# A change to a kernel

A Trainium2 kernel in raw Bass. Each change is traced through the code before it is run; then its result is given, and at the end why.

## The inputs

The reference program's inputs, by name, type and shape:

~~~text
L0_attn_a_x: float32 [1, 2048, 128]
L0_attn_a_Wq: float32 [128, 128]
L0_attn_a_Wk: float32 [128, 128]
L0_attn_a_Wv: float32 [128, 128]
L0_attn_b_Wq: float32 [128, 128]
L0_attn_b_bq: float32 [128]
L0_attn_b_Wk: float32 [128, 128]
L0_attn_b_bk: float32 [128]
L0_attn_b_Wv: float32 [128, 128]
L0_attn_b_bv: float32 [128]
L0_attn_b_Wp: float32 [128, 128]
L0_attn_b_bp: float32 [128]
L0_ffn_Wr: float32 [128, 8]
L0_ffn_br: float32 [8]
L0_ffn_W1: float32 [8, 128, 512]
L0_ffn_b1: float32 [8, 512]
L0_ffn_W2: float32 [8, 512, 128]
L0_ffn_b2: float32 [8, 128]
L1_attn_a_in_proj_w: float32 [512, 128]
L1_attn_a_conv_w: float32 [256, 1, 4]
L1_attn_a_conv_b: float32 [256]
L1_attn_a_x_proj_w: float32 [64, 256]
L1_attn_a_dt_proj_w: float32 [256, 64]
L1_attn_a_dt_proj_b: float32 [256]
L1_attn_a_A_log: float32 [256]
L1_attn_a_D: float32 [256]
L1_attn_a_out_proj_w: float32 [128, 256]
L1_attn_b_W_DQ: float32 [128, 32]
L1_attn_b_b_DQ: float32 [32]
L1_attn_b_W_UQ: float32 [32, 1024]
L1_attn_b_b_UQ: float32 [1024]
L1_attn_b_W_DKV: float32 [128, 32]
L1_attn_b_b_DKV: float32 [32]
L1_attn_b_W_UK: float32 [32, 1024]
L1_attn_b_b_UK: float32 [1024]
L1_attn_b_W_UV: float32 [32, 1024]
L1_attn_b_b_UV: float32 [1024]
L1_attn_b_W_QR: float32 [32, 256]
L1_attn_b_b_QR: float32 [256]
L1_attn_b_W_KR: float32 [128, 32]
L1_attn_b_b_KR: float32 [32]
L1_attn_b_W_O: float32 [1024, 128]
L1_attn_b_b_O: float32 [128]
L1_ffn_kernel: float32 [128, 128]
L1_ffn_bias: float32 [128]
L1_ffn_a: float32 [128, 16]
L1_ffn_b: float32 [16, 128]
L2_attn_a_W_in: float32 [128, 512]
L2_attn_a_conv_w: float32 [256, 1, 3]
L2_attn_a_conv_b: float32 [256]
L2_attn_a_W_B: float32 [256, 16]
L2_attn_a_W_C: float32 [256, 16]
L2_attn_a_A: float32 [16]
L2_attn_a_D: float32 [256]
L2_attn_a_W_out: float32 [256, 128]
L2_attn_b_wq: float32 [16, 128, 8]
L2_attn_b_bq: float32 [16, 1, 8]
L2_attn_b_wk: float32 [16, 128, 8]
L2_attn_b_bk: float32 [16, 1, 8]
L2_attn_b_wv: float32 [16, 128, 8]
L2_attn_b_bv: float32 [16, 1, 8]
L2_attn_b_wo: float32 [128, 128]
L2_attn_b_bo: float32 [128]
L2_ffn_wi: float32 [512, 128]
L2_ffn_bi: float32 [512]
L2_ffn_wo: float32 [128, 512]
L2_ffn_bo: float32 [128]
L2_ffn_lora_A: float32 [8, 16, 128]
L2_ffn_lora_B: float32 [8, 512, 16]
L2_ffn_gate_w: float32 [8, 128]
L2_ffn_gate_b: float32 [8]
L3_attn_a_Wq: float32 [128, 128]
L3_attn_a_Wk: float32 [128, 128]
L3_attn_a_Wv: float32 [128, 128]
L3_attn_a_Wkl: float32 [128, 128]
L3_attn_a_Wvl: float32 [128, 128]
L3_attn_a_haar_Wk: float32 [4, 8, 8]
L3_attn_a_haar_Wv: float32 [4, 8, 8]
L3_attn_a_haar_scale: float32 [4]
L3_attn_a_Wg: float32 [128, 256]
L3_attn_a_bg: float32 [128]
L3_attn_a_Wgo: float32 [1, 128]
L3_attn_a_bgo: float32 [1]
L3_attn_a_Wo: float32 [128, 128]
L3_attn_a_bo: float32 [128]
L3_attn_b_w_qkv: float32 [128, 384]
L3_attn_b_w_out: float32 [128, 128]
L3_attn_b_b_out: float32 [128]
L3_attn_b_mask_logits: float32 [5]
L3_ffn_gate_w: float32 [128, 8]
L3_ffn_gate_b: float32 [8]
L3_ffn_w1: float32 [8, 128, 512]
L3_ffn_b1: float32 [8, 512]
L3_ffn_w2: float32 [8, 512, 128]
L3_ffn_b2: float32 [8, 128]
~~~

## The kernel

This version passes the check below. Parts that the changes do not touch are left out, as marked.

~~~python
from contextlib import ExitStack
import numpy as np
import concourse.bass as bass
from concourse import mybir
F32 = mybir.dt.float32
BF16 = mybir.dt.bfloat16
ACT = mybir.ActivationFunctionType
ALU = mybir.AluOpType
AX = mybir.AxisListType
P = 128
T = 2048
D = 128
NT = T // P
CW = 512
NC = T // CW
TPC = CW // P
# ... lines 17 to 39 left out
    def sb(self, name, shape, dt=F32):
        return self.stack.enter_context(self.nc.sbuf_tensor(f"{self.name}_{name}", shape, dt))
# ... lines 42 to 47 left out
    def __init__(self, rows, rest, jobs, Vt, Wv, bv=None, turned=None, task=None):
        self.rows, self.rest, self.jobs, self.turned, self.Vt, self.Wv, self.bv, self.task = rows, rest, jobs, turned, Vt, Wv, bv, task
def residual_and_norm(g, pairs=None, bias=None, routed=False, first=False, jobs=(), jobs_ready=None, tables_in=None, heads=None, router=None, tokens=None):
# ... lines 51 to 53 left out
    with Stage(g, "norm") as st:
# ... lines 55 to 61 left out
        XB = 2 if tokens is None else NC
# ... lines 63 to 108 left out
        def first_part(act, n):
            if heads.turned is not None:
                act.wait_ge(turned, n + 1)
                act.activation(part(0, n), of(heads.rest, n), ACT.Identity).then_inc(first_done, 1)
# ... lines 113 to 116 left out
        def less_first(dve, n):
            dve.wait_ge(first_done, n + 1)
            rest = of(heads.rest, n)
            if heads.turned is not None:
                dve.tensor_tensor(rest, rest, part(0, n), ALU.subtract).then_inc(first_less, 1)
# ... lines 122 to 128 left out
        def second_part(act, n):
            act.wait_ge(on_dve if heads.turned is None else first_less, n + 1)
            act.activation(part(1, n), of(heads.rest, n), ACT.Identity).then_inc(second_done, 1)
        def less_second(dve, n):
            dve.wait_ge(second_done, n + 1)
            rest = of(heads.rest, n)
            dve.tensor_tensor(rest, rest, part(1, n), ALU.subtract).then_inc(second_less, 1)
# ... lines 136 to 139 left out
        with nc.Block() as block:
# ... lines 141 to 300 left out
            def _(pool):
# ... lines 302 to 312 left out
                def turn(n):
                    pool.wait_ge(on_dve, 2 * n + 2)
                    pool.tensor_tensor(of(heads.rest, n), of(heads.rest, n), of(heads.turned, n), ALU.add).then_inc(turned, 1)
                def third_part(n):
                    pool.wait_ge(second_less, n + 1)
                    pool.tensor_copy(part(2, n), of(heads.rest, n)).then_inc(third_done, 1)
# ... lines 319 to 495 left out
E_N = 8
# ... lines 497 to 499 left out
def split3(ch, dve, parts, value, rest):
    ch.link(dve.tensor_copy(parts[0], value))
    ch.link(dve.tensor_tensor(rest, value, parts[0], ALU.subtract))
    ch.link(dve.tensor_copy(parts[1], rest))
    ch.link(dve.tensor_tensor(rest, rest, parts[1], ALU.subtract))
    ch.link(dve.tensor_copy(parts[2], rest))
# ... lines 506 to 526 left out
    rows = 19
# ... lines 528 to 577 left out
    at = result_rows(n)
# ... lines 579 to 584 left out
def routed_experts(g, probability, name, b2):
    nc, W, v, X = g.nc, g.W, g.logits, g.X
    tokens, results = g.scratch["tokens"], g.scratch["results"]
    S, PICKS = SLOT_TILES, 2 * NT
    QUARTERS, PARTS = 4, 3
    PQ = PICKS // QUARTERS
    WB, XB, YB, AHEAD = 3, 10, 12, 8
# ... lines 592 to 595 left out
    with Stage(g, "routed") as st:
# ... lines 597 to 608 left out
        both = st.sb("both", [P, E_N, NT], BF16)
        upto, first = st.sb("upto", [P, E_N, NT]), st.sb("first", [P, E_N, NT])
# ... lines 611 to 616 left out
        place = st.sb("place", [P, 2, PICKS])
# ... lines 618 to 653 left out
        with nc.Block() as block:
# ... lines 655 to 804 left out
            def _(dve):
# ... lines 806 to 827 left out
                dve.tensor_tensor(in_tile[:], W["slot_tiles"].unsqueeze(1).to_broadcast([P, PICKS, S]),
                                  place[:, 0, :].unsqueeze(2).to_broadcast([P, PICKS, S]), ALU.is_equal).then_inc(in_tile_ready, 1)
                for q in range(QUARTERS):
# ... lines 831 to 834 left out
                    dve.tensor_tensor(lane[:, n, :], W["lanes"].unsqueeze(1).to_broadcast([P, PQ, P]),
                                      place[:, 1, n].unsqueeze(2).to_broadcast([P, PQ, P]), ALU.is_equal).then_inc(lane_ready, 1)
# ... lines 837 to 869 left out
                if not probability:
                    dve.wait_ge(gates_made, 2)
                    dve.tensor_reduce(gates[:], gate_table[:, 0:PARTS * S].rearrange("p (a s) -> p s a", s=S), AX.X, ALU.add).then_inc(gates_ready, 1)
# ... lines 873 to 902 left out
SETS = 3
ROW = DH + 1
SCALE = 1.0 / float(np.sqrt(DH))
def exp_steps(causal):
    if causal:
        which = [[(j, c, c) for c in range(NC)] for j in range(4)]
        which += [[(4 + i, 1, 1), (4 + i, 2, 2), (4 + i, 3, 3), (12 + i, 3, 4)] for i in range(4)]
        which += [[(8 + i, 2, 2), (8 + i, 3, 3), (9 + i, 2, 5), (9 + i, 3, 4)] for i in (0, 2)]
    else:
        which = [[(j, c, c) for c in range(NC)] for j in range(NT)]
# ... lines 913 to 915 left out
        for j, c, place in tiles:
# ... lines 917 to 922 left out
def max_units(causal):
# ... lines 924 to 926 left out
    whole = [(8 + n, 0, 1024, False) for n in range(8)]
    pairs = [(whole[4 + n], diagonal[(0, 8, 1, 9)[n]]) for n in range(4)]
    pairs += [(diagonal[low + at], diagonal[9 - low + at]) for low in (2, 3, 4) for at in (0, 8)]
    units = []
    while len(units) < 24:
        if len(units) in SINGLES:
# ... lines 933 to 939 left out
class HeadRows:
# ... lines 941 to 950 left out
        self.FILLED = 16 * sets
# ... lines 952 to 963 left out
    def copy_keys(self, eng, a):
        for i, b in enumerate(self.places[1]):
            if a == b:
                eng.dma_start(self.ks[0][DH * i:DH * (i + 1), :], self.k[a][0:DH, :]).then_inc(self.rows_in[0], 16)
# ... lines 968 to 985 left out
    n, at = 3 - a, (0, 3, 5)[a] * DH
# ... lines 987 to 989 left out
    n, at = 3 - a, (0, 3, 5)[a] * DH
# ... lines 991 to 994 left out
    rows = slice(h * DH, (h + 1) * DH)
# ... lines 996 to 1003 left out
def head_loop(g, Vt, attnT, rows, causal):
    nc = g.nc
    groups, S = exp_steps(causal)
# ... lines 1007 to 1009 left out
    units = max_units(causal)
    U = len(units)
    SB, PS = 3, 12
    AHEAD = 7 if causal else 8
# ... lines 1014 to 1025 left out
    with Stage(g, "heads") as st:
# ... lines 1027 to 1038 left out
        m, mrest = st.sb("m", [P, NT]), st.sb("mrest", [P, NT])
        mparts = st.sb("mparts", [P, 3, NT], BF16)
        mT = [st.sb(f"mT{i}", [3 * NT, P], BF16) for i in range(2)]
        m_in = [st.sem(f"m_in{i}") for i in range(SETS)]
# ... lines 1043 to 1062 left out
        with nc.Block() as block:
# ... lines 1064 to 1077 left out
            def _(sp):
# ... lines 1079 to 1090 left out
                def put_maxima(sp, h):
                    sp.wait_ge(ex_done, turned(h) + 1)
                    sp.dma_start(qs[h % SETS][TWICE:SUM_ROWS, :], mT[h % 2][:]).then_inc(m_in[h % SETS], 16)
# ... lines 1094 to 1099 left out
                sp.wait_ge(rows.filled, rows.FILLED)
# ... lines 1101 to 1123 left out
            def _(pe):
                def max_pass(xs):
# ... lines 1126 to 1140 left out
                    for x in xs:
                        _i, _half, w, diag = units[x % U]
                        if diag:
                            pe.matmul(mps[x % 2][:, w - P:w], g.ident_bf[:], g.mask_q[:], start=False, stop=True).then_inc(mx_ready, 1)
                def turn_max(h):
# ... lines 1146 to 1149 left out
                    pe.transpose(sps[e % SB][:, 0:P // 2].bitcast(BF16)[0:3 * NT, :], mparts[:].rearrange("p a t -> p (a t)"),
                                 g.ident_bf[:]).then_inc(sc_ready, 1)
                def scores(h, n, j, c, off, _place):
                    e = entry(h, n)
                    if n == 0:
                        pe.wait_ge(m_in[h % SETS], m_there(h))
# ... lines 1156 to 1161 left out
                    for low in range(0, P if diag else 0, QUAD):
                        ins = pe.matmul(sps[e % SB][low:low + QUAD, 0:P], g.ident_bf[:, low:low + QUAD], g.mask_k[:], start=False, stop=True,
                                        tile_position=(0, low))
                    ins.then_inc(sc_ready, 1)
                def product(h, s):
# ... lines 1167 to 1174 left out
                    for n, j, c, off, place in groups[s]:
                        row = 32 * (c if place < NC else place - NC)
                        p = pslot[(h * S + n) % PS][:, 0:CW - off]
                        if causal and (s == 0 or place >= NC):
# ... lines 1179 to 1186 left out
                while x < U + FIRST // 2:
# ... lines 1188 to 1190 left out
                while x < U + FIRST:
# ... lines 1192 to 1194 left out
                for h in range(HEADS):
                    for s, group in enumerate(groups):
                        for tile_of in group:
                            n = tile_of[0]
                            scores(h, *tile_of)
                            while x < due(h, n):
                                both = causal and x % U not in SINGLES
# ... lines 1202 to 1207 left out
                        late.append((h * S + group[-1][0], (h, s)))
                for _n, which in late:
                    product(*which)
                pe.wait_ge(inverted, 1)
                pe.wait_ge(spread_in, 16)
                pe.wait_ge(mx_taken, HEADS * U)
# ... lines 1214 to 1217 left out
            def _(act):
                def copy_max(h):
                    e = turned(h)
                    act.wait_ge(sc_ready, e + 1)
                    if h >= 2:
                        act.wait_ge(m_in[(h - 2) % SETS], m_there(h - 2))
                    act.activation(mT[h % 2][:], sps[e % SB][:, 0:P // 2].bitcast(BF16)[0:3 * NT, :], ACT.Identity).then_inc(ex_done, 1)
# ... lines 1225 to 1236 left out
                act.dma_start(qs[0][TWICE:SUM_ROWS, :], mT[0][:]).then_inc(m_in[0], 16)
# ... lines 1238 to 1253 left out
            def _(dve):
                def join_max(h):
                    dve.wait_ge(mx_taken, U * (h + 1))
# ... lines 1257 to 1265 left out
                for x in range(HEADS * U):
                    h, u = divmod(x, U)
                    i, half, w, _d = units[u]
# ... lines 1269 to 1294 left out
        rows = HeadRows(mem.enter_context(Stage(g, "head_rows")), SETS, TWICE, g.minus[0:3, :], True)
# ... lines 1296 to 1301 left out
        head_loop(g, Vt, attnT, rows, causal=False)
# ... lines 1303 to 1307 left out
        rows = HeadRows(mem.enter_context(Stage(g, "head_rows")), SETS, TWICE, g.minus[0:3, :], True)
# ... lines 1309 to 1326 left out
        head_loop(g, Vt, attnT, rows, causal=True)
# ... lines 1328 to 1333 left out
        rows = HeadRows(mem.enter_context(Stage(g, "head_rows")), SETS, TWICE, g.minus[0:3, :], True)
# ... lines 1335 to 1373 left out
        head_loop(g, Vt, attnT, rows, causal=False)
# ... lines 1375 to 1400 left out
        both = st.sb("both", [P, 2, DI])
# ... lines 1402 to 1729 left out
def lora_experts(g):
    nc, nT, yT, W, ready = g.nc, g.nT, g.yT, g.W, g.loaded["L2f"]
    BANKS, UNITS = 4, NC * NF
    with ExitStack() as stages:
# ... lines 1734 to 1737 left out
        st = stages.enter_context(Stage(g, "lora"))
# ... lines 1739 to 1748 left out
        with nc.Block() as block:
            @block.tensor
            def _(pe):
# ... lines 1752 to 1767 left out
                def first(u):
# ... lines 1769 to 1789 left out
                for u in range(UNITS):
# ... lines 1791 to 1794 left out
                    first(u)
# ... lines 1796 to 1807 left out
            def _(act):
# ... lines 1809 to 1811 left out
                def relu(u, which, there, done):
# ... lines 1813 to 1816 left out
                    act.activation(hr[which][u % 2][:], hps[u % BANKS][:], ACT.Relu, bias=W["L2f_bi"][:, f:f + 1]).then_inc(done, 1)
# ... lines 1818 to 1826 left out
            def _(dve):
                out = Chain(dve, o_ready)
                def masked(c, which):
                    dve.wait_ge(e_ready, 2 * c + which + 1)
                    dve.tensor_tensor(am[which][:, chunk(c)], aT[:, chunk(c)], eps[:], ALU.mult).then_inc(am_ready, 1)
# ... lines 1832 to 1851 left out
MLA_H, DC, DK = 8, 32, 128
MLA_SCALE = 1.0 / float(np.sqrt(DK + DC))
KC = 2 * DC
TRIPLE = 3 * DC
def latent_attention(g):
    nc, W, ready, nT = g.nc, g.W, g.loaded["L1b"], g.nT
    with Stage(g, "mla_mem") as mem:
        keys = mem.sb("keys", [P, T])
# ... lines 1860 to 1865 left out
        with Stage(g, "mla_loop_mem") as lm:
# ... lines 1867 to 1870 left out
            q_side = [lm.sb(f"q_side{i}", [P, CW], BF16) for i in range(2)]
            minus = lm.sb("minus", [P, P], BF16)
            residual_and_norm(g, *g.pending, jobs=[Job(keys, [(W["L1b_Wk2"], nT)], W["L1b_bk2"]),
                                                   Job(cq, [(W["L1b_Wq"], nT)], W["L1b_bq"])], jobs_ready=ready)
            with Stage(g, "mla_prep") as st:
                vps = st.ps("vps", [P, NT, DC])
                gps = st.ps("gps", [P, MLA_H, DC + 1])
# ... lines 1878 to 1883 left out
                def copies(rows, source):
                    return [(maps[rows, :, :].rearrange("p h (r a) -> p h r a", r=4), source[:, :, 0:DC].unsqueeze(2).to_broadcast([DC, MLA_H, 4, DC])),
                            (tilt[rows, :], source[:, :, DC])]
                with nc.Block() as block:
                    @block.tensor
                    def _(pe):
                        uq, uk, uv, wo = (W[f"L1b_{n}"].rearrange("p (h j) -> p h j", h=MLA_H) for n in ("UQ1T", "UKT", "UVT", "WO"))
                        for h in range(MLA_H):
                            for low in (0, KC):
                                ins = pe.matmul(gps[low:low + DC, h, :], uk[:, h, :], uq[:, h, :], start=True, stop=True, tile_position=(0, low))
                        ins.then_inc(g_ready, 1)
                        for i in range(NT):
                            ins = pe.matmul(vps[:, i, :], nT[:, tile(i)], W["L1b_Wk"][:, 0:DC], start=True, stop=True)
# ... lines 1897 to 1905 left out
                    def _(pool):
                        pool.memset(minus[:], -1.0).then_inc(cleared, 1)
                        for t in q_side:
                            pool.memset(t[:], 0.0).then_inc(cleared, 1)
                        pool.wait_ge(cleared, 3)
                        for c in range(NC):
                            r = slice(DC * c, DC * (c + 1))
                            pool.tensor_copy(queries[r, :], cq[r, chunk(c)]).then_inc(copied, 1)
                    @block.vector
                    def _(dve):
# ... lines 1916 to 1919 left out
                        dve.memset(Vt[:, :, DC:2 * DC], 1.0)
                        dve.memset(rough_q[TRIPLE:TRIPLE + 3, :], 1.0)
                        dve.wait_ge(g_ready, 1)
                        for low in (0, KC):
                            for out, value in copies(slice(low, low + DC), gps[low:low + DC, :, :]):
# ... lines 1925 to 1930 left out
                        dve.tensor_tensor(Vt[:, :, 0:DC], vps[:], W["L1b_bkv"].unsqueeze(1).to_broadcast([P, NT, DC]), ALU.add)
# ... lines 1932 to 1938 left out
                    def _(act):
                        for low in (DC, KC + DC):
                            for out, value in copies(slice(low, low + DC), rope[low:low + DC]):
# ... lines 1942 to 1951 left out
            latent_head_loop(g, kh, queries, rough_q, q_side, minus, keys, maps, tilt, Vt, pc)
        residual_and_norm(g, [(pc[0], Bm[:, 0, :]), (pc[1], Bm[:, 1, :])], ybias[:])
def latent_head_loop(g, kh, queries, rough_q, q_side, minus, keys, maps, tilt, Vt, pc):
    nc = g.nc
    S = NT * 2
    U = NT * 2
    RING = 3
    SLOTS = 6
# ... lines 1960 to 1965 stand in the diff
    DIRECT = 12
    ADDS = DIRECT - 1
    PARTS = 3 * NT
    LASTH = MLA_H - 1
    K_ROWS = TRIPLE + 3
    with Stage(g, "latent_heads") as st:
        ring = [st.ps(f"ring{i}", [P, 2 * CW]) for i in range(RING)]
        ops = st.ps("ops", [P, CW])
        misc = st.ps("misc", [P, CW])
        tps = misc[:, 0:P // 2].bitcast(BF16)
        tilt_rows = misc[:].bitcast(BF16)
        rough_k = [st.sb(f"rough_k{i}", [P, T], BF16) for i in range(2)]
        tiltT = st.sb("tiltT", [PARTS, MLA_H, P], BF16)
# ... lines 1979 to 1981 left out
        STAGED = 2 * (MLA_H - KEPT)
# ... lines 1983 to 1987 left out
        kh_in = [st.sem(f"kh_in{i}") for i in range(3)]
        tilt_rest = pslot[0][:, 0:P].rearrange("p (h t) -> p h t", h=MLA_H)
        tilt_parts = pslot[1][:].bitcast(BF16)[:, 0:MLA_H * PARTS].rearrange("p (h a t) -> p h a t", h=MLA_H, a=3)
# ... lines 1991 to 1997 stand in the diff
        (k_ready, k_copied, k_rounded, k_rest, sc_ready, ex_done, pv_done, z_done, mx_ready, mx_taken, m_split,
         m_turned, m_copied, o_copied, o_out, dve_done, dve_cleared) = (st.sem(n) for n in (
             "k_ready", "k_copied", "k_rounded", "k_rest", "sc_ready", "ex_done", "pv_done", "z_done",
             "mx_ready", "mx_taken", "m_split", "m_turned", "m_copied", "o_copied", "o_out", "dve_done", "dve_cleared"))
        tilt_ready, tilt_split_done, tilt_split, tilt_turned, tilt_scaled, tilt_copied = (st.sem(n) for n in (
            "tilt_ready", "tilt_split_done", "tilt_split", "tilt_turned", "tilt_scaled", "tilt_copied"))
# ... lines 2004 to 2006 left out
        def rows_of(h):
            return pc[h // 4][DC * (h % 4):DC * (h % 4 + 1), :]
        def slot(p, h):
            return pslot[(S * h + p) % SLOTS]
        def sums_done(h):
            return (added_last, 0) if h == LASTH else (added, ADDS * h)
        def taken(eng, p, h):
            if p // 2 < DIRECT:
# ... lines 2015 to 2035 stand in the diff
            return ring[home[place[which]]]
        def bank(which, x):
            return pair_of(which)[:, x * CW:(x + 1) * CW]
        freed = {place["score", h, p]: (ex_done, S * h + p + 1) for h in range(MLA_H) for p in range(S)}
        freed.update({place["max", h, u]: (mx_taken, U * h + u + 1) for h in range(MLA_H) for u in range(U)})
        freed.update({place["keys", h, x]: (k_rest, 2 * h + x + 1) for h in range(KEPT) for x in range(2)})
# ... lines 2042 to 2044 stand in the diff
            if previous[place[which]] is not None:
                pe.wait_ge(*freed[previous[place[which]]])
        def half_of(pair):
            return slice(2 * CW * pair, 2 * CW * (pair + 1))
        def add_pair(eng, h, j, x):
            done, base = sums_done(h)
            eng.wait_ge(ex_done, S * h + 2 * j + x + 1)
            if j > 1:
                eng.wait_ge(done[x], base + j - 1)
            so_far = slot(x, h)[:] if j == 1 else psum[h % 2][:, x, :]
            eng.tensor_tensor(psum[h % 2][:, x, :], so_far, slot(2 * j + x, h)[:], ALU.add).then_inc(done[x], 1)
        with nc.Block() as block:
            @block.sync
            def _(sp):
                def store(sp, h):
                    sp.wait_ge(o_divided, h + 1)
                    for c in range(NC if h + 1 < MLA_H else 2):
# ... lines 2062 to 2074 stand in the diff
                    h, at = KEPT + i // 2, half_of(i % 2)
                    sp.wait_ge(staged_made, 2 * i + 2)
                    sp.dma_start(g.scratch["latent_keys"][h][:, at], staged[i % 4][0:DC, :]).then_inc(staged_out[i % 4], 16)
                    sp.wait_ge(staged_rest, i + 1)
                    sp.dma_start(g.scratch["latent_rough"][h][:, at], staged_rough[i % 4][0:TRIPLE, :]).then_inc(staged_rough_out[i % 4], 16)
# ... lines 2080 to 2088 stand in the diff
                        for i in range(4):
                            sp.wait_ge(staged_rough_out[i], 16 * STAGED // 4)
                    if h + 2 < MLA_H:
                        sp.wait_ge(sc_ready, 2 * S * h + 1)
# ... lines 2093 to 2100 left out
            def _(pool):
                for i in range(STAGED):
                    low = staged_rough[i % 4][DC:KC, :]
                    pool.wait_ge(staged_made, 2 * i + 2)
                    pool.tensor_tensor(low, staged[i % 4][DC:KC, :], low, ALU.subtract).then_inc(staged_rest, 1)
                for i in range(4):
                    pool.wait_ge(staged_rough_out[i], 16 * STAGED // 4)
                for h in range(LASTH):
# ... lines 2109 to 2114 left out
            def _(pe):
                def make_keys(h, pair):
                    wait_for_banks(pe, ("keys", h, pair))
                    for x in range(2):
                        half = slice(KC * x, KC * (x + 1))
                        pe.matmul(bank(("keys", h, pair), x), maps[half, h, :], keys[half, chunk(2 * pair + x)], start=True, stop=True).then_inc(k_ready, 1)
                def max_pair(h, u):
                    i, pair = u % NT, u // NT
                    if i == 0:
                        if h < KEPT:
                            pe.wait_ge(k_rest, 2 * h + pair + 1)
# ... lines 2126 to 2128 left out
                    for x in range(2):
                        ins = pe.matmul(bank(("max", h, u), x), rough_q[0:K_ROWS, tile(i)], rough_k[h % 2][0:K_ROWS, chunk(2 * pair + x)],
                                        start=True, stop=True)
                    ins.then_inc(mx_ready, 1)
                def turn_max(h):
# ... lines 2134 to 2143 stand in the diff
                            pe.wait_ge(kh_in[h % 3], 16 * NC * (h // 3 + (0 if h % 3 < KEPT else 1)))
                    wait_for_banks(pe, ("score", h, p))
                    for x in range(2):
                        c = 2 * (p % 2) + x
                        r = slice(DC * c, DC * (c + 1))
                        pe.matmul(bank(("score", h, p), x), kh[h % 3][r, tile(p // 2)], queries[r, :], start=True, stop=False,
                                  tile_position=(DC * c, 0))
                    for x in range(2):
                        c = 2 * (p % 2) + x
                        r = slice(DC * c, DC * (c + 1))
                        pe.matmul(bank(("score", h, p), x), minus[r, :], q_side[h % 2][r, :], start=False, stop=True,
                                  tile_position=(DC * c, 0)).then_inc(sc_ready, 1)
                def product(h, j):
# ... lines 2157 to 2165 left out
                    if j >= DIRECT:
                        for c in range(NC):
                            pe.matmul(misc[DC * c:DC * (c + 1), :], Vt[:, 0, DC:2 * DC], at[c], start=(j == DIRECT), stop=False,
                                      tile_position=(0, DC * c))
                    for c in range(NC):
                        ins = pe.matmul(ops[DC * c:DC * (c + 1), :], Vt[:, j, 0:DC], at[c], start=(j == 0), stop=(j == NT - 1),
                                        tile_position=(0, DC * c))
                    ins.then_inc(pv_done, 1)
                def denominators(h):
                    done, base = sums_done(h)
                    for x in range(2):
                        pe.wait_ge(done[x], base + ADDS)
                    for c in range(NC):
                        ins = pe.matmul(misc[DC * c:DC * (c + 1), :], Vt[:, 0, DC:2 * DC],
# ... lines 2180 to 2190 stand in the diff
                ins.then_inc(tilt_turned, 1)
                for u in range(2):
                    max_pair(0, u)
                for pair in range(2):
                    make_keys(1, pair)
                for u in range(2, U):
# ... lines 2197 to 2207 stand in the diff
                    for p in range(S):
                        scores(h, p)
                        if p % 2:
                            for unit in maxima_at(h, p - 1):
# ... lines 2212 to 2219 left out
                            denominators(h - 1)
                        if h + 1 < MLA_H and p == TURNED:
                            turn_max(h + 1)
                product(LASTH, NT - 1)
# ... lines 2224 to 2233 stand in the diff
                    act.wait_ge(k_ready, 2 * (2 * KEPT + i + 1))
                    if i == 0:
                        act.wait_ge(tilt_split, 1)
                    if i >= 4:
                        act.wait_ge(staged_rough_out[i % 4], 16 * (i // 4))
                    act.activation(staged_rough[i % 4][0:TRIPLE, :], source[0:TRIPLE, :], ACT.Identity).then_inc(staged_made, 1)
                    if i >= 4:
                        act.wait_ge(staged_out[i % 4], 16 * (i // 4))
                    act.activation(staged[i % 4][0:KC, :], source[0:KC, :], ACT.Identity).then_inc(staged_made, 1)
# ... lines 2243 to 2262 stand in the diff
                act.wait_ge(tilt_scaled, 1)
                for h in range(MLA_H):
                    for p in range(S):
                        n = S * h + p
# ... lines 2267 to 2281 left out
                take_product(LASTH)
                act.wait_ge(o_divided, MLA_H)
                for c in range(2, NC):
                    act.dma_start(rows_of(LASTH)[:, chunk(c)], osb[DC * c:DC * (c + 1), :]).then_inc(o_late, 16)
                act.wait_ge(o_late, 32)
            @block.vector
            def _(dve):
                LINKS = 6
                def split_tilt():
                    dve.wait_ge(tilt_ready, 1)
                    value = ops[:, 0:MLA_H * NT].rearrange("p (t h) -> p h t", h=MLA_H)
                    ch = Chain(dve, tilt_split_done)
                    split3(ch, dve, [tilt_parts[:, :, a, :] for a in range(3)], value, tilt_rest)
                    dve.nop().then_inc(tilt_split, 1)
# ... lines 2296 to 2302 stand in the diff
                    dve.tensor_reduce(mx[:, u % NT, u // NT:u // NT + 1], pair_of(("max", h, u))[:], AX.X, ALU.max).then_inc(mx_taken, 1)
                def split_max(h):
# ... lines 2305 to 2311 stand in the diff
                    at = misc[:, piece * CW // 4:(piece + 1) * CW // 4]
                    dve.reciprocal(at, at).then_inc(o_inverted, 1)
                def divide(h):
# ... lines 2315 to 2317 left out
                dve.memset(mparts[:], 0.0).then_inc(dve_cleared, 1)
                split_tilt()
                for pair in range(2):
                    rest_of_keys(0, pair)
                dve.wait_ge(dve_cleared, 1)
                for u in range(2):
                    maximum(0, u)
                for pair in range(2):
# ... lines 2326 to 2334 stand in the diff
                        if p % 2:
                            for q in (p - 1, p):
                                for unit in maxima_at(h, q):
                                    maximum(*unit)
                                    if unit[1] == U - 1:
                                        split_max(unit[0])
                        if h == LASTH and LAG <= p < 2 * DIRECT + LAG and (p - LAG) // 2:
# ... lines 2342 to 2349 left out
                for piece in range(4):
                    invert(LASTH, piece)
                divide(LASTH)
# ... lines 2353 to 2363 left out
NINE_IN = 16 * 4
LOCAL_SETS = 5
DIRECT = 2
DIRECT_IN = 16 * 6
LOCAL_FILLED = 4
def local_head_loop(g, Vt, attnT, rows_of):
# ... lines 2370 to 2372 left out
    LEAD, LAG = 8, 2
    def rows_there(h):
        first = DIRECT_IN if h % LOCAL_SETS < DIRECT else NINE_IN + (16 if h % LOCAL_SETS == LOCAL_FILLED else 0)
        return first + NINE_IN * (h // LOCAL_SETS)
    def m_there(h):
        return 16 * (h // LOCAL_SETS + 1)
    def due(n):
        return min(N, n + 1 + G + LEAD, G + 2 + 2 * (n + 1))
    TURN_AT = {2: 1, 4: 2}
    TURN_AT.update({G * h - 5: h for h in range(3, HEADS)})
    with Stage(g, "local_heads") as st:
# ... lines 2384 to 2395 left out
        mrest = st.sb("mrest", [P, NT])
        mparts = st.sb("mparts", [P, 3, NT], BF16)
        mT = [st.sb(f"mT{i}", [3 * NT, P], BF16) for i in range(2)]
        m_in = [st.sem(f"m_in{i}") for i in range(LOCAL_SETS)]
        o_out, o_more = [st.sem(f"o_out{i}") for i in range(2)], [st.sem(f"o_more{i}") for i in range(2)]
        (dve_cleared, sc_ready, ex_done, pv_done, mx_ready, mx_taken, m_split, m_turned, m_copied, o_copied, spread_in,
         inverted, spread_done, joined, v_shifted) = (st.sem(n) for n in (
             "dve_cleared", "sc_ready", "ex_done", "pv_done", "mx_ready", "mx_taken", "m_split", "m_turned",
# ... lines 2404 to 2412 left out
        with nc.Block() as block:
            @block.gpsimd
            def _(pool):
# ... lines 2416 to 2418 left out
                def split(h):
                    pool.wait_ge(mx_taken, G * (h + 1))
                    if h:
                        pool.wait_ge(m_turned, h)
                    split3(ch, pool, [mparts[:, a, :] for a in range(3)], m[h % 2][:], mrest[:])
# ... lines 2424 to 2432 left out
            def _(sp):
                def load(sp, h):
                    load_nine(g, sp, h, qs[h % LOCAL_SETS], ks[h % LOCAL_SETS], rows_in[h % LOCAL_SETS])
                def put_maxima(sp, h):
                    sp.wait_ge(m_copied, h + 1)
                    sp.dma_start(qs[h % LOCAL_SETS][PAIRS * DH:PAIRS * DH + 3, :], mT[h % 2][:]).then_inc(m_in[h % LOCAL_SETS], 16)
# ... lines 2439 to 2441 left out
                sp.wait_ge(rows_of.filled, rows_of.FILLED)
# ... lines 2443 to 2466 left out
            def _(pe):
                def max_group(n):
# ... lines 2469 to 2475 left out
                    for low in range(0, P, STRIP):
                        pe.matmul(bank[low:low + STRIP, 0:TPC * NEAR], g.ident_bf[:, low:low + STRIP], seen[:], start=True, stop=False,
# ... lines 2478 to 2485 left out
                def turn_max(h):
# ... lines 2487 to 2489 left out
                    pe.transpose(turned[:], mparts[:].rearrange("p a t -> p (a t)"), g.ident_bf[:]).then_inc(m_turned, 1)
                def scores(n):
                    h, x = divmod(n, G)
                    q, k = qs[h % LOCAL_SETS][0:PAIRS * DH + 3, :], ks[h % LOCAL_SETS][0:PAIRS * DH + 3, :]
                    if x == 0:
                        pe.wait_ge(m_in[h % LOCAL_SETS], m_there(h))
# ... lines 2496 to 2498 left out
                    for low in range(0, P, STRIP):
                        pe.matmul(s[low:low + STRIP, :], g.ident_bf[:, low:low + STRIP], seen[:], start=True, stop=False, tile_position=(0, low))
# ... lines 2501 to 2543 left out
            def _(act):
                def copy_max(h):
                    act.wait_ge(m_turned, h + 1)
                    if h >= 2:
                        act.wait_ge(m_in[(h - 2) % LOCAL_SETS], m_there(h - 2))
                    act.activation(mT[h % 2][:], turned[:], ACT.Identity).then_inc(m_copied, 1)
# ... lines 2550 to 2557 left out
                act.dma_start(qs[0][PAIRS * DH:PAIRS * DH + 3, :], mT[0][:]).then_inc(m_in[0], 16)
# ... lines 2559 to 2603 left out
RING = 5
# ... lines 2605 to 2670 left out
def linear_levels(g, qp, qtok, ntok, Wc, tri, means, own_head, fixed_in, glob):
    nc, nT = g.nc, g.nT
    with Stage(g, "linear") as st:
        tps = [st.ps(f"tps{i}", [P, 2 * CW]) for i in range(2)]
# ... lines 2675 to 2681 left out
        ktok = [st.sb(f"ktok{i}", [P, 2, P]) for i in range(RING)]
        v1 = [st.sb(f"v1_{i}", [P, 2, VH + HEADS]) for i in range(RING)]
# ... lines 2684 to 2697 left out
        LEAD = 6
        def carried(n):
            return (NT - 1) * (n // NT) + n % NT
        def of(ring, n):
            return ring[(n // 2) % RING][:, n % 2, :]
        with nc.Block() as block:
            @block.tensor
            def _(pe):
# ... lines 2706 to 2726 left out
                def prefix(n):
# ... lines 2728 to 2730 left out
                    for x in range(2):
                        ins = pe.matmul(tps[n % 2][:, chunk(x)], tri, prod[n % 3][:, chunk(x)], start=True, stop=True)
# ... lines 2733 to 2749 left out
                for p in range(LEAD // 2):
# ... lines 2751 to 2753 left out
                for n in range(STEPS):
# ... lines 2755 to 2759 left out
                    if n % 2 == 0 and n + LEAD < STEPS:
                        keys_values((n + LEAD) // 2)
                    if n % TPC == 1 and NT <= n + LEAD + 1 < STEPS:
                        mean_group((n + LEAD + 1) // TPC)
# ... lines 2764 to 2768 left out
            def _(act):
                def key_halves(p):
# ... lines 2771 to 2776 left out
                    if p >= RING:
                        act.wait_ge(den_ready, 2 * (p - RING) + 2)
                        act.wait_ge(state_summed, carried(2 * (p - RING) + 1) + (0 if (2 * (p - RING) + 1) % NT == NT - 1 else 1))
                    act.activation(v1[p % RING][:, :, 0:VH], kvps[:, :, P:2 * P], ACT.Identity).then_inc(v_ready, 1)
# ... lines 2781 to 2797 left out
                act.wait_ge(ones_set, RING)
                for p in range(LEAD // 2):
                    key_halves(p)
                for n in range(STEPS):
                    if n >= 2 and (n - 2) % NT:
                        copy_earlier(n - 2)
                    if n % 2 == 0 and n + LEAD < STEPS:
                        key_halves((n + LEAD) // 2)
                    if n % TPC == 1 and NT <= n + LEAD + 1 < STEPS:
                        copy_mean((n + LEAD + 1) // TPC)
# ... lines 2808 to 2810 left out
            def _(dve):
                def queries(n):
                    return qtok[:, tile(n % NT)].rearrange("p (h d) -> p h d", d=DH)
                def times_queries(n):
# ... lines 2815 to 2817 left out
                    dve.tensor_tensor(terms[n % 4][:, 0:VH, 0:DH].rearrange("p (e h) d -> p e h d", h=HEADS),
                                      tps[n % 2][:].rearrange("p (e h d) -> p e h d", h=HEADS, d=DH),
# ... lines 2820 to 2859 left out
            def _(pool):
                def keys(p):
                    pool.wait_ge(rounded, 2 * p + 2)
                    pool.wait_ge(r_ready, p + 1)
                    if p >= RING:
                        pool.wait_ge(den_ready, 2 * (p - RING) + 2)
                        pool.wait_ge(state_summed, carried(2 * (p - RING) + 1) + (0 if (2 * (p - RING) + 1) % NT == NT - 1 else 1))
                    pool.tensor_tensor(ktok[p % RING][:], e[p % 2][:], r[p % 2][:], ALU.add).then_inc(k_ready, 1)
# ... lines 2868 to 2893 left out
                pool.wait_ge(ones_set, RING)
                for p in range(2):
                    keys(p)
                for n in range(STEPS):
                    products(n)
                    if n % 2 and n + 3 < STEPS:
                        keys((n + 3) // 2)
# ... lines 2901 to 2991 left out
SCRATCH = [("latent_keys", (MLA_H, DC, T), F32), ("latent_rough", (MLA_H, 3 * DC, T), BF16), ("q_parts", (5, P, T), BF16), ("k_parts", (3, P, T), BF16),
           ("tokens", (T, D), F32), ("results", (2 * T + SLOT_TILES * P, D), F32)]
def layout(a):
    groups = {}
    def put(group, name, rows):
        rows = np.asarray(rows)
        groups.setdefault(group, []).append((name, rows.reshape(rows.shape[0], -1)))
# ... lines 2999 to 3081 left out
    rope = np.concatenate([b["W_QR"], b["b_QR"][None]]).reshape(DC + 1, MLA_H, DC).transpose(2, 1, 0).reshape(DC, MLA_H * (DC + 1))
# ... lines 3083 to 3091 left out
    for level in range(LEVELS):
        for n in ("haar_Wk", "haar_Wv"):
# ... lines 3094 to 3096 left out
            haar.append(full[:, by_column] if n == "haar_Wv" else full)
# ... lines 3098 to 3128 left out
def hale_fixed():
    s, t = np.arange(P)[:, None], np.arange(P)[None, :]
    parts = [(s <= t) * 1.0]
    for level in range(LEVELS):
        size = 2 ** (level + 1)
        parts.append(np.where((s <= t) & (s // size == t // size), (np.float32(1.0) / (t % size + 1).astype(np.float32)), 0.0))
# ... lines 3135 to 3162 left out
def shape_constants():
# ... lines 3164 to 3181 left out
    pair = np.zeros((3 * P, 32))
# ... lines 3183 to 3196 left out
        def sb(name, shape, dt=F32):
            return ctx.enter_context(nc.sbuf_tensor(name, shape, dt))
# ... lines 3199 to 3213 left out
        at = 0
        for name, rows, cols in const_cols:
# ... lines 3216 to 3221 left out
        g.ident_bf = sb("ident_bf", [P, P], BF16)
# ... lines 3223 to 3251 left out
                    dve.tensor_copy(t[0:32, :], g.W["pair"][:, i * P:(i + 1) * P])
# ... lines 3253 to 3298 left out
        at = 0
        for _, rows in members:
# ... lines 3301 to 3306 left out
    at, const_cols = 0, []
# ... lines 3308 to 3319 left out
~~~

## The check

Each version is built for the chip and then run in the instruction-level simulator with its race detector on. The run must end, and the outputs must be finite and agree with the reference within bounds. A version can fail by a data race, a semaphore race, a deadlock, NaN or inf, wrong values, a read of memory that it has not written, or a refusal by the build. The simulator fills memory that was never written with NaN and refuses most reads of bytes that still belong to an earlier tile. The race detector takes semaphore waits and drains, with what follows from them, as order. Queue order serves between TensorE's matmuls and transposes, except in the row-tile case below; on another engine it does not order a compute instruction's write after an earlier compute instruction's read, whatever the distance. It also counts as data races, when nothing orders them, two engines on one PSUM bank and 32-partition quadrant, reads included; two matmuls from different row tiles of one tiling mode into one bank and quadrant; and two Pool instructions in which different Q7 cores both read or both write the same 16 partitions, the cores being counted from each operand's start partition. A wait on an engine's compute instruction covers its earlier compute instructions. Most reads of SBUF or PSUM bytes last written under another tensor's name are refused, padding included.

## Change 1, to the kernel above

~~~diff
--- before.py
+++ after.py
@@ -1960,6 +1960,8 @@
     AHEAD = 10
     SUMS = 9
     KEPT = 2
+    LEAD = 4
+    FILLED = (AHEAD - LEAD)
     TURNED = 25
     LAG = 3
     INVERT = (11, 12, 13, 14)
@@ -1991,7 +1993,7 @@
         osb = st.sb("osb", [P, CW])
         mx = st.sb("mx", [P, NT, 2])
         m, mrest = misc[:, P:P + NT], misc[:, P + NT:P + 2 * NT]
-        mparts = st.sb("mparts", [P, P // NT, NT], BF16)
+        mparts = st.sb("mparts", [P, P], BF16)
         mT = [st.sb(f"mT{i}", [P, P], BF16) for i in range(2)]
         m_in = [st.sem(f"m_in{i}") for i in range(2)]
         tilt_in = [st.sem(f"tilt_in{i}") for i in range(2)]
@@ -2015,21 +2017,36 @@
                 done, base = sums_done(h)
                 eng.wait_ge(done[p % 2], base + max(1, p // 2))
         def maxima_at(h, p):
-            v = h * U + p + AHEAD
-            return [(1 + v // U, v % U)] if v < U * LASTH else []
+            j = p // 2
+            if h == 0 and j < FILLED:
+                vs = [LEAD + 3 * j] if p % 2 == 0 else [LEAD + 3 * j + 1, LEAD + 3 * j + 2]
+            else:
+                vs = [h * U + p + AHEAD]
+            return [(1 + v // U, v % U) for v in vs if v < U * LASTH]
         STAGE_AT = {4 + 2 * i: i for i in range(STAGED)}
-        passes = [("keys", 0, 0), ("keys", 0, 1)] + [("max", 0, u) for u in range(2)] + [("keys", 1, 0), ("keys", 1, 1)]
-        for u in range(2, U):
-            passes += [("keys", KEPT + STAGE_AT[u] // 2, STAGE_AT[u] % 2)] if u in STAGE_AT else []
+        passes = [("keys", 0, 0), ("keys", 0, 1)] + [("max", 0, u) for u in range(2)] + [("keys", 1, 0), ("keys", 1, 1)] + [("max", 0, u) for u in (2, 3)]
+        home = [n % RING for n in range(len(passes))]
+        for u in range(4, U):
+            if u in STAGE_AT:
+                passes.append(("keys", KEPT + STAGE_AT[u] // 2, STAGE_AT[u] % 2))
+                home.append((STAGE_AT[u] + 2) % RING)
             passes.append(("max", 0, u))
-        passes += [("max", 1, u) for u in range(AHEAD)]
-        home = [n % RING for n in range(len(passes))]
+            home.append((home[-1] + 1) % RING)
+        for u in range(LEAD):
+            passes.append(("max", 1, u))
+            home.append((home[-1] + 1) % RING)
+        named = {home[-3]: 0, home[-2]: 2, home[-1]: 1}
+        home = [named[n] for n in home]
+        first = 0
         for h in range(MLA_H):
             for j in range(NT):
                 units = maxima_at(h, 2 * j) + maxima_at(h, 2 * j + 1)
                 passes += [("score", h, 2 * j), ("score", h, 2 * j + 1)] + [("max", *unit) for unit in units]
-                first = j % 2
-                home += [first, 2, 1 - first, first] if units else [(2 * j) % RING, (2 * j + 1) % RING]
+                if units:
+                    home += [first, 2] + [1 - first, first, 1 - first][:len(units)]
+                    first = first if len(units) == 3 else 1 - first
+                else:
+                    home += [(2 * j) % RING, (2 * j + 1) % RING]
         place = {which: n for n, which in enumerate(passes)}
         previous = [max((m for m in range(n) if home[m] == home[n]), default=None) for n in range(len(passes))]
         def pair_of(which):
@@ -2042,8 +2059,11 @@
         freed.update({place["keys", KEPT + i // 2, i % 2]: (staged_made, 2 * i + 2) for i in range(STAGED)})
         assert sorted(freed) == list(range(len(passes)))
         def wait_for_banks(pe, which):
-            if previous[place[which]] is not None:
-                pe.wait_ge(*freed[previous[place[which]]])
+            old = previous[place[which]]
+            if old is not None:
+                pe.wait_ge(*freed[old])
+                if passes[old][0] == "keys" and passes[old][1] < KEPT:
+                    pe.wait_ge(k_copied, 2 * passes[old][1] + passes[old][2] + 1)
         def half_of(pair):
             return slice(2 * CW * pair, 2 * CW * (pair + 1))
         def add_pair(eng, h, j, x):
@@ -2062,13 +2082,13 @@
                         q = DC * c
                         sp.dma_start(rows_of(h)[:, chunk(c)], osb[q:q + DC, :]).then_inc(o_out, 16)
                 def load_tilt(h):
+                    sp.wait_ge(tilt_copied, 1 if h < 2 else 2)
                     sp.dma_start(rough_k[h % 2][TRIPLE:K_ROWS, :], tiltT[:, h, :]).then_inc(tilt_in[h % 2], 16)
                 def load_keys(h):
                     for c in range(NC):
                         sp.dma_start(kh[h % 3][DC * c:DC * (c + 1), :], g.scratch["latent_keys"][h]).then_inc(kh_in[h % 3], 16)
                 def load_rough(h):
                     sp.dma_start(rough_k[h % 2][0:TRIPLE, :], g.scratch["latent_rough"][h]).then_inc(tilt_in[h % 2], 16)
-                sp.wait_ge(tilt_copied, 1)
                 load_tilt(0)
                 load_tilt(1)
                 for i in range(STAGED):
@@ -2080,9 +2100,7 @@
                 for h in range(MLA_H):
                     sp.wait_ge(m_copied, h + 1)
                     for c in range(NC):
-                        for a in range(3):
-                            at = a * NT + TPC * c
-                            sp.dma_start(q_side[h % 2][DC * c + a:DC * c + a + 1, :], mT[h % 2][at:at + TPC, :]).then_inc(m_in[h % 2], 16)
+                        sp.dma_start(q_side[h % 2][DC * c:DC * c + 3, :], mT[h % 2][3 * TPC * c:3 * TPC * (c + 1), :]).then_inc(m_in[h % 2], 16)
                     if h == 0:
                         for i in range(4):
                             sp.wait_ge(staged_out[i], 16 * STAGED // 4)
@@ -2134,10 +2152,10 @@
                     pe.wait_ge(m_split, h + 1)
                     if h >= 2:
                         pe.wait_ge(o_divided, h - 1)
-                    pe.transpose(tps, mparts[:].rearrange("p a t -> p (a t)"), g.ident_bf[:]).then_inc(m_turned, 1)
+                    pe.transpose(tps, mparts[:], g.ident_bf[:]).then_inc(m_turned, 1)
                 def scores(h, p):
                     if p == 0:
-                        pe.wait_ge(m_in[h % 2], 16 * 3 * NC * (h // 2 + 1))
+                        pe.wait_ge(m_in[h % 2], 16 * NC * (h // 2 + 1))
                         if h < KEPT:
                             pe.wait_ge(k_copied, 2 * h + 2)
                         else:
@@ -2180,11 +2198,11 @@
                                         psum[h % 2][:, c // 2, (c % 2) * CW:(c % 2 + 1) * CW],
                                         start=False, stop=True, tile_position=(0, DC * c))
                     ins.then_inc(z_done, 1)
-                for pair in range(2):
-                    make_keys(0, pair)
                 for t in range(NT):
                     ins = pe.matmul(ops[:, 8 * t:8 * (t + 1)], keys[0:KC, tile(t)], tilt[0:KC, :], start=True, stop=True)
                 ins.then_inc(tilt_ready, 1)
+                for pair in range(2):
+                    make_keys(0, pair)
                 pe.wait_ge(tilt_split, 1)
                 for h in range(MLA_H):
                     ins = pe.transpose(tilt_rows[0:PARTS, h * P:(h + 1) * P], tilt_parts[:, h].rearrange("p a t -> p (a t)"), g.ident_bf[:])
@@ -2197,11 +2215,11 @@
                     if u in STAGE_AT:
                         make_keys(KEPT + STAGE_AT[u] // 2, STAGE_AT[u] % 2)
                     max_pair(0, u)
-                for u in range(AHEAD // 2):
+                for u in range(2):
                     max_pair(1, u)
-                pe.wait_ge(tilt_copied, 1)
+                pe.wait_ge(tilt_copied, 2)
                 turn_max(0)
-                for u in range(AHEAD // 2, AHEAD):
+                for u in range(2, LEAD):
                     max_pair(1, u)
                 pe.wait_ge(tilt_scaled, 1)
                 for h in range(MLA_H):
@@ -2224,10 +2242,12 @@
                 denominators(LASTH)
             @block.scalar
             def _(act):
-                def take_keys(h, pair):
+                def round_keys(h, pair):
                     at, n = half_of(pair), 2 * h + pair + 1
                     act.wait_ge(k_ready, 2 * n)
                     act.activation(rough_k[h % 2][0:TRIPLE, at], pair_of(("keys", h, pair))[0:TRIPLE, :], ACT.Identity).then_inc(k_rounded, 1)
+                def copy_keys(h, pair):
+                    at = half_of(pair)
                     act.activation(kh[h % 3][:, at], pair_of(("keys", h, pair))[:], ACT.Identity).then_inc(k_copied, 1)
                 def stage_keys(i):
                     source = pair_of(("keys", KEPT + i // 2, i % 2))
@@ -2243,20 +2263,25 @@
                 def copy_max(h):
                     act.wait_ge(m_turned, h + 1)
                     if h >= 2:
-                        act.wait_ge(m_in[h % 2], 16 * 3 * NC * (h // 2))
+                        act.wait_ge(m_in[h % 2], 16 * NC * (h // 2))
                     act.activation(mT[h % 2][:], tps, ACT.Identity).then_inc(m_copied, 1)
                 def take_product(h):
                     act.wait_ge(pv_done, NT * (h + 1))
                     if h:
                         act.wait_ge(o_out, 16 * NC * h)
                     act.activation(osb[:], ops[:], ACT.Identity).then_inc(o_copied, 1)
-                for pair in range(2):
-                    take_keys(0, pair)
+                round_keys(0, 0)
+                round_keys(0, 1)
+                rows = tilt_rows[0:PARTS, :].rearrange("p (h q) -> p h q", q=P)
                 act.wait_ge(tilt_turned, 1)
-                act.activation(tiltT[:], tilt_rows[0:PARTS, :].rearrange("p (h q) -> p h q", q=P), ACT.Identity).then_inc(tilt_copied, 1)
+                act.activation(tiltT[:, 0:2, :], rows[:, 0:2, :], ACT.Identity).then_inc(tilt_copied, 1)
+                copy_keys(0, 0)
+                copy_keys(0, 1)
+                act.activation(tiltT[:, 2:MLA_H, :], rows[:, 2:MLA_H, :], ACT.Identity).then_inc(tilt_copied, 1)
                 act.activation(tilt_bias[:], ops[:, 0:MLA_H * NT].rearrange("p (t h) -> p h t", h=MLA_H), ACT.Identity, scale=MLA_SCALE).then_inc(tilt_scaled, 1)
                 for pair in range(2):
-                    take_keys(1, pair)
+                    round_keys(1, pair)
+                    copy_keys(1, pair)
                 for i in range(STAGED):
                     stage_keys(i)
                 copy_max(0)
@@ -2296,7 +2321,6 @@
                 def rest_of_keys(h, pair):
                     dve.wait_ge(k_rounded, 2 * h + pair + 1)
                     low = rough_k[h % 2][DC:KC, half_of(pair)]
-                    dve.wait_ge(k_copied, 2 * h + pair + 1)
                     dve.tensor_tensor(low, pair_of(("keys", h, pair))[DC:KC, :], low, ALU.subtract).then_inc(k_rest, 1)
                 def maximum(h, u):
                     dve.wait_ge(mx_ready, U * h + u + 1)
@@ -2305,7 +2329,9 @@
                     dve.wait_ge(mx_taken, U * (h + 1))
                     ch = Chain(dve, dve_done, base=LINKS * h)
                     ch.link(dve.tensor_reduce(m, mx[:], AX.X, ALU.max))
-                    split3(ch, dve, [mparts[:, a, :] for a in range(3)], m, mrest)
+                    by_chunk = mparts[:, 0:PARTS].rearrange("p (c a t) -> p c a t", c=NC, a=3)
+                    whole, rest = (at.rearrange("p (c t) -> p c t", c=NC) for at in (m, mrest))
+                    split3(ch, dve, [by_chunk[:, :, a, :] for a in range(3)], whole, rest)
                     assert ch.n == LINKS
                     dve.nop().then_inc(m_split, 1)
                 def invert(h, piece):
@@ -2326,9 +2352,9 @@
                     rest_of_keys(1, pair)
                 for u in range(2, U):
                     maximum(0, u)
-                dve.wait_ge(tilt_copied, 1)
+                dve.wait_ge(tilt_copied, 2)
                 split_max(0)
-                for u in range(AHEAD):
+                for u in range(LEAD):
                     maximum(1, u)
                 for h in range(MLA_H):
                     for p in range(S):
~~~

### Trace

1. Hunks in order, all in `latent_head_loop`.
- H1: constants `LEAD = 4`, `FILLED = 6`.
- H2: `mparts` reshaped to `[P, P]` bf16, same 256 bytes per partition.
- H3: `maxima_at`, `passes`, `home` rebuilt; touches ring banks, `previous`.
- H4: `wait_for_banks` adds a `k_copied` wait after kept-keys passes.
- H5: the `tilt_copied` wait moves into `load_tilt`.
- H6: one `mT` to `q_side` DMA per chunk; `m_in` gets 4 increments per head.
- H7: transpose operand `mparts[:]`; `m_in` wait `16 * NC * (h // 2 + 1)`.
- H8: tilt matmuls before `make_keys(0, pair)`.
- H9: PE prologue uses `LEAD`, `tilt_copied` 2.
- H10: `take_keys` split into `round_keys` and `copy_keys`.
- H11: `copy_max` count; ACT prologue reordered; `tiltT` copy split in two.
- H12: `rest_of_keys` loses `dve.wait_ge(k_copied, ...)`.
- H13: `split_max` writes `mparts` by chunk.
- H14: DVE prologue uses `tilt_copied` 2 and `LEAD`.

2. H3, lists. U = S = 32, STAGED = 12, `STAGE_AT` = {4:0, 6:1, ..., 26:11}. For h = 0, j = 0..5, v runs 4,5,6 up to 19,20,21; at j = 6, p = 12 gives v = 22. With u = 0..3 from `LEAD`, every max unit appears once, so the `freed` assert holds. Homes before renaming: keys00 0, keys01 1, max00 2, max01 0, keys10 1, keys11 2, max02 0, max03 1. Staged i = 0 gets 2, max04 0, max05 1; staged 1 gets 0. The last three homes are successive residues, so `named` is a permutation of three keys. `home` grows by 2 + len(units), with len 3 or 2, matching `passes`. The PE order inside the main loop is partly left out (lines 2212 to 2219).

3. H12, the removed wait. Accesses to one ring pair after `make_keys`:
- ACT `round_keys`: reads `pair_of(("keys", h, pair))[0:TRIPLE, :]`, increments `k_rounded`.
- ACT `copy_keys`: reads `pair_of(("keys", h, pair))[:]`, partitions 0 to 127 of both banks, increments `k_copied`, with no wait in its body.
- DVE `rest_of_keys`: waits `k_rounded >= 2h + pair + 1`, reads `pair_of(...)[DC:KC, :]`, partitions 32 to 63, quadrant 1 of both banks, increments `k_rest`.
Both engines read quadrant 1 of the same two banks. Before the change the `k_copied` wait placed the DVE read after the ACT copy. What orders them now?

4. Head 0. ACT runs `round_keys(0, 0)`, `round_keys(0, 1)`, `act.wait_ge(tilt_turned, 1)`, the first `tiltT` copy, `copy_keys(0, 0)`, `copy_keys(0, 1)`. DVE runs `split_tilt()`, then `rest_of_keys(0, 0)`, `rest_of_keys(0, 1)`. Could the wait on `tilt_turned` cover the DVE reads? `tilt_turned` comes from the PE transposes, which follow `pe.wait_ge(tilt_split, 1)`; `tilt_split` is raised at the end of `split_tilt`, before either `rest_of_keys`. `make_keys(0, 0)` and `make_keys(0, 1)` have `previous` None. The PE wait on `k_rest` sits in `max_pair(0, 0)`, after the transposes. So ACT learns nothing of `k_rest`. In the other direction, DVE waits for `k_rounded` 1 and 2 only; those instructions precede `copy_keys` on ACT, so the wait does not cover it. The printed ACT prologue has no gap between these lines. `copy_keys(0, 0)` and `rest_of_keys(0, 0)` are unordered on one bank and quadrant, and so is pair 1.

5. Does it matter that both are reads? The check counts two engines on one PSUM bank and quadrant as a data race, reads included. The Trainium skill, "PSUM — Partial Sum Buffer", states that a ScalarE read with a VectorE read in one bank and quadrant raises the collision error and can return wrong data. The race stands.

6. Head 1. ACT: `round_keys(1, 0)` waits `k_ready >= 6`, raises `k_rounded` to 3, and `copy_keys(1, 0)` follows at once. DVE `rest_of_keys(1, 0)` starts on `k_rounded >= 3`. `k_ready` 6 implies `k_rest` of head 0 through PE, but not `k_rest` 3. Both reads are released by the same event, so they also overlap in time. A second instance, and pair 1 a further one.

7. H4, bank reuse and deadlock. max01 reuses the home of keys00: PE waits `k_rest >= 1` and `k_copied >= 1`. `copy_keys(0, 0)` needs only `tilt_turned`, raised earlier on PE, so no cycle. keys10 reuses keys01: `k_copied >= 2`, reachable. max03 reuses keys10 (`k_copied` 3), staged 0 reuses keys11 (`k_copied` 4), both raised after `k_ready` 6 and 8. The overwrite is ordered; this wait does nothing for step 4.

8. H5, H9, H11, H14, `tilt_copied`. Two ACT increments in queue order: 1 for heads 0 and 1, 2 for the rest. `load_tilt(h)` reads `tiltT[:, h, :]` behind the matching count. `misc` is overwritten by `turn_max(0)` and `split_max(0)`, each after `tilt_copied >= 2`. `tilt_bias` reads `ops` after `tilt_turned`, which follows the DVE reads through `tilt_split`. The two `tiltT` writes are disjoint. Closed by those waits.

9. H8. The tilt matmuls write `ops`, `make_keys` the ring; `tilt_ready` and `k_ready` counts are unchanged. Any wait at the head of the PE block is left out.

10. H2, H6, H7, H13. `by_chunk` has c = 4, a = 3, t = 48 / 12 = 4; `whole` is [P, 4, 4], matching. Column 12c + 4a + t becomes row 12c + 4a + t of `mT`. The DMA takes 12 rows of 128 into 3 rows of 512: part a, tokens of chunk c in order, 1536 elements each side. Whether the builder accepts the 12 to 3 mapping depends on code not printed; the Trainium skill does not say. Columns 48 to 127 are written by `dve.memset(mparts[:], 0.0)`. `m_in` rises 64 per head: `scores` waits 64 at h = 0 and 256 at h = 7, `copy_max` 64 at h = 2 and 192 at h = 7. The counts agree.

11. Weighing. The lists, semaphore counts and layouts close, and no cycle turned up in the prologue. A build refusal of the DMA of step 10 is a remote possibility resting on unseen behaviour. The fault certain on every schedule is the unordered pair of PSUM reads: ACT `copy_keys(0, 0)` over all partitions against DVE `rest_of_keys(0, 0)` on partitions 32 to 63 of the same ring banks, repeated for the other three kept passes. The forecast is a data race, reported as a PSUM bank conflict in the prologue of `latent_head_loop`.

Verdict before the run: it fails with a data race (chance of passing: 4 in 100).

### Result

The version failed with a data race.

~~~text
PsumBankConflict: PSUM bank conflict (core 0): Activation READ(21_latent_heads_ring0) and the earlier DVE READ(21_latent_heads_ring0) both use PSUM bank 0, partitions 32-63, and nothing orders them: the earlier instruction is DVE instruction #1365 and engine Activation is only synchronized with DVE instructions through #1364.
Prior Instruction I-24088 : DVE TensorTensor wait:S[21_latent_heads_k_rounded]>=1 out=[dt.bfloat16@21_latent_heads_rough_k0_set+65536:[[2048, 32], [1, 1024]]] in=[dt.float32@21_latent_heads_ring0_set+32768:[[1024, 32], [1, 1024]], dt.bfloat16@21_latent_heads_rough_k0_set+65536:[[2048, 32], [1, 1024]]] op=AluOpType.subtract  update:S[21_latent_heads_k_rest]++1
Current Instruction I-23000 : ACT Activation out=[dt.float32@18_mla_loop_mem_kh0_set:[[2048, 128], [1, 1024]]] in=[dt.float32@21_latent_heads_ring0_set:[[1024, 128], [1, 1024]], 0, 1, 0] func=ActivationFunctionType.Identity  update:S[21_latent_heads_k_copied]++1
~~~

## Trying a fix

Trace steps 3, 4 and 6 found this fault. DVE #1365, waiting for `k_rounded` 1, is `rest_of_keys(0, 0)`; Activation, synchronized through #1364, runs `copy_keys(0, 0)`. Bank 0, partitions 32-63, needs order. A `k_rest` wait in `copy_keys` orders all four pairs and keeps the early subtraction.

~~~diff
--- before.py
+++ after.py
@@ -2249,4 +2249,5 @@
                 def copy_keys(h, pair):
                     at = half_of(pair)
+                    act.wait_ge(k_rest, 2 * h + pair + 1)
                     act.activation(kh[h % 3][:, at], pair_of(("keys", h, pair))[:], ACT.Identity).then_inc(k_copied, 1)
                 def stage_keys(i):
~~~

The count `2 * h + pair + 1` names the matching DVE subtraction, so each full copy follows it. `rest_of_keys` needs only `k_rounded`, raised before that copy. For head 1, DVE first takes two maxima, whose PE passes need only head 0 copies, head 0 subtractions and the head 0 tilt load, so no cycle appears. No memory is added. The remaining risk is a hidden second fault in the new ring order, or in the values carried by the 12-row to 3-row DMA. Chance of passing: 85 in 100.

The patched version passed the check.

The run confirms that `act.wait_ge(k_rest, 2 * h + pair + 1)` cures the conflict without a deadlock; the patched version was not run on a chip. `copy_keys(1, 0)` stands before `round_keys(1, 1)` on ACT, so the rounding also waits for `k_rest` 3. That the first two maxima "need only head 0 copies" is partly a guess at left-out lines of `max_pair`. No other hunk was tested alone.

## Why change 1 failed

The rule comes from the check and from the Trainium skill, "PSUM — Partial Sum Buffer": two engines may not use one bank and quadrant at once, reads included. In the kernel above, `dve.wait_ge(k_copied, 2 * h + pair + 1)` in `rest_of_keys` kept the two reads apart. On a chip, that page reports status 1004 and mostly wrong data for readers that collide (this kernel on a chip: not run).

The trace in hindsight. Step 9 is false where it says that any wait at the head of the PE block is left out: the diff prints those lines, directly after `ins.then_inc(z_done, 1)`, and no wait stands before the tilt matmuls. Step 4 decided the case by following both engines' waits, and step 5 supplied the rule; both hold. Step 10 is wrong that the builder's acceptance of the 12 to 3 mapping rests only on code not printed, and step 11 repeats this as unseen behaviour: in the kernel above, which passes, the DMA in `load_tilt` already takes 48 rows of 128 from `tiltT` into 3 rows of 2048. For the new DMA itself the doubt is settled for the build and the simulator, since the patched version keeps that line and passed. In step 6, "so they also overlap in time" does not follow: `rest_of_keys(1, 0)` also stands behind `maximum(0, 0)` and `maximum(0, 1)` on DVE, so the code shows only that nothing orders the two reads. The instances in step 6 and pair 1 of step 4 were not reported. Step 2 left PE lines unseen, and its "len 3 or 2" omits the empty lists from `p = 22` of head 6 on, for which `home` grows by 2; neither bears on the fault.

To carry over. When a change removes or moves a wait between two engines that use PSUM, list the bank and 32-partition quadrant of each access and find the semaphore chain that orders each pair of accesses that share both. Two reads need that order as much as a write and a read do.
